# A change to a kernel

A Trainium2 kernel in raw Bass. Each change is traced through the code before it is run; then its result is given, and at the end why.

## The inputs

From the reference program:

~~~python
kernel_name = 'mk_early_fusion_d1_tok_img1024_r4_e53ca8'
~~~

The reference program's inputs, by name, type and shape:

~~~text
x: float32 [16, 3, 96, 96]
txt: float32 [16, 32, 256]
L0_tok_cls_token: float32 [1, 1, 256]
L0_tok_cls_pos_embedding: float32 [1, 1, 256]
L0_tok_ln1_g: float32 [768]
L0_tok_ln1_b: float32 [768]
L0_tok_W: float32 [768, 256]
L0_tok_bias: float32 [256]
L0_tok_ln2_g: float32 [256]
L0_tok_ln2_b: float32 [256]
L0_attn_wq: float32 [256, 256]
L0_attn_wk: float32 [256, 256]
L0_attn_wv: float32 [256, 256]
L0_attn_wo: float32 [256, 256]
L0_ffn_gate_w: float32 [8, 256]
L0_ffn_beta: float32 [8]
L0_ffn_gate_proj_w: float32 [8, 256, 512]
L0_ffn_up_proj_w: float32 [8, 256, 512]
L0_ffn_down_proj_w: float32 [8, 512, 256]
L0_ffn_shared_gate_w: float32 [1, 256, 512]
L0_ffn_shared_up_w: float32 [1, 256, 512]
L0_ffn_shared_down_w: float32 [1, 512, 256]
~~~

## The kernel

This version passes the check below. Parts that the changes do not touch are left out, as marked.

~~~python
from contextlib import ExitStack
import numpy as np
import concourse.bass as bass
from concourse import mybir
F32 = mybir.dt.float32
BF16 = mybir.dt.bfloat16
I32 = mybir.dt.int32
ALU = mybir.AluOpType
ACT = mybir.ActivationFunctionType
AX_X = mybir.AxisListType.X
P = 128
B = 16
C, IMG, PS = 3, 96, 16
HP = IMG // PS
NPATCH = HP * HP
PD = C * PS * PS
PDC = PD // P
TXT = 32
S = 1 + NPATCH + TXT
D = 256
DC = D // P
NH, HD = 16, 16
HPT = P // HD
TOK = B * S
PAIRS = B // 2
PT = 96
NPT = B * NPATCH // PT
E, M, K = 8, 512, 2
MC = M // P
NT = -(-TOK // P)
LAST = TOK - (NT - 1) * P
NB = (K * TOK + E * (P - 1)) // P
# ... lines 33 to 37 left out
def shape_constants():
# ... lines 39 to 53 left out
    ident = np.eye(P, dtype=f)
    causal = np.where(np.arange(S)[None] > np.arange(S)[:, None], FAR, 0.0).astype(f)
    before = (np.arange(P)[:, None] < np.arange(P)[None]).astype(f)
    first = np.tile(E - np.arange(E, dtype=f), NT)
# ... lines 58 to 62 left out
    rows = np.concatenate([first, steps, lower, blocks])
# ... lines 64 to 66 left out
class Chain:
    def __init__(self, eng, sem):
        self.eng, self.sem, self.base, self.n = eng, sem, 0, 0
    def enter(self, round_, per):
        self.start, self.per = self.n, per
        self.base = round_ * per
    def leave(self, rounds):
        assert self.n - self.start == self.per, (self.n - self.start, self.per)
        self.n = self.start + rounds * self.per
        self.base = 0
# ... lines 77 to 80 left out
def build(nc, a, out):
    ctx = ExitStack()
    with ctx:
        def sb(name, shape, dt=F32):
            return ctx.enter_context(nc.sbuf_tensor(name, shape, dt))
        def sem(name):
            return ctx.enter_context(nc.semaphore(name))
# ... lines 88 to 92 left out
        h1_d = nc.dram_tensor("h1_d", [TOK, D], F32).ap()
# ... lines 94 to 103 left out
        ident = sb("ident", [P, P])
        identb = sb("identb", [P, P], BF16)
        causalb = sb("causalb", [S, S], BF16)
        beforeb = sb("beforeb", [P, P], BF16)
        onesb = sb("onesb", [P, P], BF16)
        zero = sb("zero", [P, D])
        TE = NT * E
        NR = 2 * TE + E * E + NB * E
        route = sb("route", [P, NR + TE])
        beta = sb("beta", [P, E])
        cls = sb("cls", [1, 2 * D])
        stats = sb("stats", [P, 12])
        stats_all = sb("stats_all", [P, 6 * B])
        mv = sb("mv", [P, 2 * 2])
# ... lines 118 to 123 stand in the diff
        mx = sb("mx", [S, NH])
        rs = sb("rs", [S, NH])
# ... lines 126 to 132 stand in the diff
        csel = sb("csel", [P, K * NT])
        stream = sb("stream", [P, B * D])
        h_all = stream[0:S, :]
        acc = stream[:, 0:NT * D]
        class Arena:
            def __init__(self, name, words):
                self.whole, self.words, self.at = sb(name, [P, words]), words, 0
            def take(self, rows, words):
                part = self.whole[0:rows, self.at:self.at + words]
                self.at += words
                assert self.at <= self.words
                return part
            def again(self):
                self.at = 0
        early = Arena("early", 2 * PD + 3 * PDC * PT + 2 * D + NPT * D + 2 * PDC * D)
# ... lines 148 to 154 left out
        early.again()
        n_t = early.take(S, 2 * D)
        W2 = DC * 2 * S
        nT, qc, kc, qs, ks, qr, kr = (early.take(P, W2) for _ in range(7))
        VW = 2 * NH * (HD + 1)
# ... lines 160 to 166 stand in the diff
        late = Arena("late", max(DC * HPT * 2 * S + 3 * NH * S, NT * D + 5 * D + 4 * M, NPT * PD))
        xp = late.take(PT, NPT * PD)
        late.again()
        kbd = late.take(P, DC * HPT * 2 * S)
# ... lines 171 to 177 stand in the diff
        hb = late.take(P, M)
        hT = late.take(P, M)
        yb = [late.take(P, D) for _ in range(2)]
        late.again()
        gath = [[late.take(P, D) for _ in range(K)] for _ in range(3)]
        ps = ctx.enter_context(nc.psum_tensor("ps", [P, 8, 512], F32))
# ... lines 184 to 191 left out
        s_const = sem("const_made")
        s_zero = sem("zero_made")
        s_rows0 = sem("rows_cleared")
        xp_in = sems("xp_in", NPT)
# ... lines 196 to 214 left out
        shifted = sem("shifted")
        exp_done = sem("exp_done")
        probT_psum = sem("probT_psum")
        probT_ready = sem("probT_ready")
        v_done = sem("v_done")
        v_ready = sem("v_ready")
        pv_done = sem("pv_done")
        o_normed = sem("o_normed")
        oT_psum = sem("oT_psum")
        oT_ready = sem("oT_ready")
        wo_done = sem("wo_done")
        resid_done = sem("resid_done")
        moved = sem("moved")
        deviated = sem("deviated")
# ... lines 229 to 237 stand in the diff
        picked = sem("picked")
        c_ready = sem("c_ready")
        slots_ready = sem("slots_ready")
        scattered = sem("scattered")
        x_in = sems("x_in", 2)
        xT_psum = sem("xT_psum")
        xT_ready = sem("xT_ready")
        g_done = sem("g_done")
        u_done = sem("u_done")
        silu_done = sem("silu_done")
        h_ready = sem("h_ready")
# ... lines 249 to 261 left out
        def bc(ap, shape):
            return ap.broadcast_to(shape)
# ... lines 264 to 272 left out
        var_all = mv_all[:, :].rearrange("p (i k) -> p i k", k=2)[:, :, 1]
# ... lines 274 to 280 left out
        def _(sp):
            for i in range(NPT):
                sp.dma_start(xp[:, i * PD:(i + 1) * PD], a["patches"][i * PT:(i + 1) * PT, :]).then_inc(xp_in[i], 16)
                if i == 0:
                    sp.dma_start(ln1gb[:, :], a["ln1gb"]).then_inc(s_w1, 16)
                    sp.dma_start(ident[:, :], a["c_ident"]).then_inc(s_w1, 16)
            for i, n in enumerate(("bias", "ln2_g", "ln2_b")):
                sp.dma_start(rowp[:, i * D:(i + 1) * D], a[n].partition_broadcast(PT)).then_inc(s_c, 16)
            sp.dma_start(pe[:, :], a["c_pe"]).then_inc(s_c, 16)
            def store_patches(i, par):
                sp.wait_ge(patch_out, i + 1)
                sp.dma_start(patches_d[bass.ds(i * PT, PT), :], yt[par][:, :]).then_inc(patch_stored[par], 16)
# ... lines 293 to 295 left out
            for par in range(2):
                sp.wait_ge(patch_stored[par], 16 * (NPT // 2))
            sp.dma_start(h_all[1:1 + NPATCH, :].rearrange("p (b d) -> p b d", b=B),
                         patches_d.rearrange("(b p) d -> p b d", b=B)).then_inc(h_in, 16)
            gu_v = wgu[:, :].rearrange("p (e c x m) -> p e c x m", e=E + 1, c=DC, x=2)
            dn_v = wdn[:, :].rearrange("p (e c n) -> p e c n", e=E + 1, c=MC)
            for e in (E, *range(E)):
                for x, (all_w, shared) in enumerate((("gate_w", "sgate_w"), ("up_w", "sup_w"))):
                    src = a[shared][0] if e == E else a[all_w][e]
# ... lines 305 to 319 stand in the diff
                sp.dma_start(xin[par][:, :], rows_d[bass.ds(j * P, P), :]).then_inc(x_in[par], 16)
            sp.wait_ge(scattered, 16 * K * NT)
            load_x(0, 0, True)
            load_x(1, 1, True)
            rounds = (NB - 2) // 2
# ... lines 325 to 329 left out
            for t in range(NT):
                rows = P if t < NT - 1 else LAST
                sp.wait_ge(tile_out, t + 1)
                sp.dma_start(out[t * P:t * P + rows, :], acc[0:rows, t * D:(t + 1) * D]).then_inc(out_stored, 16)
            sp.wait_ge(out_stored, 16 * NT)
        @block.gpsimd
        def _(pool):
# ... lines 337 to 339 left out
            pool.dma_start(beforeb[:, :], a["c_before"]).then_inc(s_cb, 16)
            nc.gpsimd.memset(onesb[:, :], 1.0).then_inc(s_const, 1)
            def rope_pool(p, first=False):
# ... lines 343 to 347 left out
                nc.gpsimd.tensor_tensor(kr[:, :], kc[:, :], ks[:, :], ALU.add).then_inc(kr_ready, 1)
# ... lines 349 to 354 left out
            def patch_end(i, par):
# ... lines 356 to 358 left out
                nc.gpsimd.tensor_tensor(y, y, pe[:, bass.ds(i * D, D)], ALU.add).then_inc(patch_out, 1)
# ... lines 360 to 364 left out
            pool.wait_ge(h_in, 16)
            nc.gpsimd.memset(v_sb[:, :], 1.0).then_inc(s_const, 1)
            pool.wait_ge(s_w2, 16 * 9)
            rope_pool(0, True)
            with pool.Fori(1, PAIRS) as p:
# ... lines 370 to 375 stand in the diff
                rows = P if t < NT - 1 else LAST
                for k in range(K):
                    nc.gpsimd.indirect_dma_start(
                        out=rows_d, out_offset=bass.IndirectOffsetOnAxis(ap=slot[k][0:rows, t:t + 1], axis=0),
# ... lines 380 to 386 stand in the diff
                    pool.wait_ge(tile_out, t - 2)
                for k in range(K):
                    nc.gpsimd.indirect_dma_start(
                        out=gath[t % 3][k][0:rows, :], out_offset=None, in_=y_d,
                        in_offset=bass.IndirectOffsetOnAxis(ap=slot[k][0:rows, t:t + 1], axis=0)
                    ).then_inc(gathered[t % 3], 16)
        @block.scalar
        def _(act):
# ... lines 395 to 410 left out
            def deviation(count):
                act.wait_ge(moved, count)
                nc.scalar.activation(dev[0:PT, :], mv[0:PT, :].rearrange("p (i k) -> p i k", k=2)[:, :, 1], ACT.Sqrt,
                                     bias=eps[0:PT, :]).then_inc(deviated, 1)
# ... lines 415 to 432 left out
            for g, (b0, b1) in enumerate(GROUPS):
                act.wait_ge(image_moved, g + 1)
                nc.scalar.activation(dev_all[0:S, b0:b1], var_all[0:S, b0:b1], ACT.Sqrt,
                                     bias=eps[0:S, :]).then_inc(deviated, 1)
# ... lines 437 to 450 left out
            def expo(n, b):
                act.wait_ge(shifted, n + 1)
                nc.scalar.activation(prob[b][:, :], prob[b][:, :], ACT.Exp, scale=HD ** -0.5).then_inc(exp_done, 1)
            def probT_copies(n, first=False):
                for k in range(4):
                    act.wait_ge(probT_psum, n * 4 + (k + 1))
                    if not first:
                        act.wait_ge(pv_done, n * 4 + k - 3)
                    nc.scalar.activation(probT[:, k * QC:(k + 1) * QC], ps_pt[k % 2][0:S, :],
                                         ACT.Copy).then_inc(probT_ready, 1)
            def oT_copy(n, first=False):
# ... lines 462 to 464 left out
                nc.scalar.activation(oT[:, :], ps_oT, ACT.Copy).then_inc(oT_ready, 1)
            def slot_even(p, parity, before=True, following=True):
                n = p * 2
                if before:
                    probT_copies(n - 1)
                if following:
                    nT_copy(p + 1)
# ... lines 472 to 481 stand in the diff
            act.wait_ge(s_const, 2)
            act.wait_ge(s_zero, 1)
            act.dma_start(rows_d.rearrange("(j p) d -> p j d", p=P),
                          bc(zero[:, :].unsqueeze(1), [P, NB, D])).then_inc(s_rows0, 16)
# ... lines 486 to 518 stand in the diff
                    act.wait_ge(y_stored[par], (j - (NT + par)) * 8)
                nc.scalar.activation(yb[par][:, :], ps[:, 6, 0:D], ACT.Copy).then_inc(y_ready, 1)
                act.wait_ge(y_ready, j + 1)
                act.dma_start(y_d[bass.ds((j - NT) * P, P), :], yb[par][:, :]).then_inc(y_stored[par], 16)
            def run(first, n):
# ... lines 524 to 537 stand in the diff
                        step(r * 2 + (first + 4 + o), 4 + o)
                for k in range(4 + 2 * rounds, n + 2):
# ... lines 540 to 545 stand in the diff
                pe_.wait_ge(x_normed, i + 1)
                if not first:
                    pe_.wait_ge(affine_done, i)
                for c in range(PDC):
                    ins = nc.tensor.transpose(ps[:, c // 3, (c % 3) * PT:(c % 3 + 1) * PT],
# ... lines 551 to 623 left out
            def pv_of(n, b, k, parity):
                pe_.wait_ge(probT_ready, n * 4 + k + 1)
                for h in range(k * QH, (k + 1) * QH):
                    at = (b * NH + h) * (HD + 1)
# ... lines 628 to 635 left out
            def wo_of(n, first=False):
                pe_.wait_ge(oT_ready, n + 1)
                if not first:
                    pe_.wait_ge(resid_done, n)
# ... lines 640 to 643 left out
            def context(n, b, pair, parity, first=False, output=True, out_first=False, nT_next=None):
# ... lines 645 to 647 left out
                pe_.wait_ge(v_ready, pair + 1)
                if output:
                    wo_of(n - 1, out_first)
                if not first:
                    pe_.wait_ge(oT_ready, n)
                pv_of(n, b, 0, parity)
                probT_of(n, b, 2)
                pv_of(n, b, 1, parity)
                probT_of(n, b, 3)
                if nT_next is not None:
# ... lines 658 to 676 stand in the diff
            pe_.wait_ge(s_w2, 16 * 9)
            pe_.wait_ge(s_cb, 16 * 3)
            pe_.wait_ge(patch_read, NPT)
            nT_of(0)
            qk_of(0)
            v_of(0)
            scores(0, 0, True)
            pe_.wait_ge(v_ready, 1)
# ... lines 685 to 729 stand in the diff
                for c in range(DC):
                    ins = nc.tensor.transpose(ps[:, 4, c * P:(c + 1) * P], xin[par][:, c * P:(c + 1) * P], ident[:, :])
                ins.then_inc(xT_psum, 1)
            def gate_up(j, par, e, first):
                pe_.wait_ge(xT_ready, j + 1)
                if not first:
                    pe_.wait_ge(h_ready, j - 1)
                for x, done in enumerate((g_done, u_done)):
                    for c in range(DC):
                        at = (c * 2 + x) * M
                        ins = nc.tensor.matmul(ps[:, 2 * par + x, :], xT[:, c * P:(c + 1) * P],
                                               wgu[:, bass.ds(e * (DC * 2 * M) + at, M)],
                                               start=(c == 0), stop=(c == DC - 1))
                    ins.then_inc(done, 1)
            def h_transpose(j):
                pe_.wait_ge(h_ready, j + 1)
                pe_.wait_ge(hT_ready, j)
                for c in range(MC):
                    ins = nc.tensor.transpose(ps[:, 5, c * P:(c + 1) * P], hb[:, c * P:(c + 1) * P], ident[:, :])
                ins.then_inc(hT_psum, 1)
# ... lines 750 to 761 left out
            def run(first, n):
                def x_T(j, k):
                    if first:
                        x_transpose(j, k % 2, (j - (first + k % 2)) * 8 + 16)
                def full(j, k, t=True, g=True, h=True, d=True):
                    if t:
                        x_T(j + 1, k + 1)
                    if g:
                        gate_up(j, (first + k) % 2, expert_of(j, first), first == 0 and k < 2)
                    if h:
# ... lines 772 to 785 stand in the diff
            pe_.wait_ge(slots_ready, 2)
            run(NT, NB)
        @block.vector
        def _(dve):
            link = Chain(dve, dve_step)
            def moments(src, rows, width, st, out_mv):
                half = width // 512 + 1
                w = width // half
                for i in range(half):
                    ins = nc.vector.bn_stats(st[0:rows, 6 * i:6 * i + 6], src[:, i * w:(i + 1) * w])
                link(ins)
                return nc.vector.bn_aggr(out_mv, st[0:rows, 0:6 * half])
            def normed(dst, src, mean, inv):
# ... lines 799 to 805 stand in the diff
                                  bc(ln1gb[:, PDC:].unsqueeze(2), [P, PDC, PT])).then_inc(ln1b_ready, 1)
            for par in range(2):
                dve.wait_ge(xp_in[par], 16)
                ins = moments(xp[:, par * PD:(par + 1) * PD], PT, PD, stats, mv[0:PT, 2 * par:2 * par + 2])
                if par == 0:
                    link(ins)
            ins.then_inc(moved, 1)
            nc.vector.tensor_tensor(wgain.rearrange("p (c n) -> p c n", c=PDC), wpatch.rearrange("p (c n) -> p c n", c=PDC),
                                    bc(ln1gb[:, 0:PDC].unsqueeze(2), [P, PDC, D]), ALU.mult).then_inc(gained, 1)
            dve.wait_ge(deviated, 1)
            link(nc.vector.reciprocal(rstd[0:PT, :], dev[0:PT, :]))
            for par in range(2):
                normed(xn[par], xp[:, par * PD:(par + 1) * PD], mv[0:PT, 2 * par:2 * par + 1], rstd[0:PT, par:par + 1]).then_inc(x_normed, 1)
# ... lines 819 to 821 left out
            nc.vector.tensor_tensor(pe.rearrange("p (t d) -> p t d", t=NPT), pe.rearrange("p (t d) -> p t d", t=NPT),
                                    bc(rowp[:, 2 * D:3 * D].unsqueeze(1), [PT, NPT, D]), ALU.add).then_inc(pe_made, 1)
            dve.wait_ge(s_cls, 32)
            nc.vector.tensor_tensor(cls[0:1, 0:D], cls[0:1, 0:D], cls[0:1, D:2 * D], ALU.add).then_inc(s_clsadd, 1)
# ... lines 826 to 885 left out
            def shift(n, b, first=False):
                if not first:
                    dve.wait_ge(probT_psum, n * 4 - 4)
                nc.vector.tensor_tensor(prob[b][:, :].rearrange("p (g h k) -> p g h k", g=4, h=QH), ps_s,
                                        bc(mx_v.unsqueeze(3), [S, 4, QH, S]), ALU.subtract).then_inc(shifted, 1)
# ... lines 891 to 895 left out
            def norm_o(n, first=False):
                dve.wait_ge(pv_done, n * 4 + 4)
# ... lines 898 to 900 left out
                    dve.wait_ge(oT_psum, n)
                nc.vector.tensor_tensor(on[:, :].rearrange("p (h d) -> p h d", h=NH), o_v[:, :, 0:HD],
                                        bc(rs[:, :].unsqueeze(2), [S, NH, HD]), ALU.mult).then_inc(o_normed, 1)
            def resid(n):
# ... lines 905 to 918 stand in the diff
                if not first:
                    resid(n - 2)
                shift(n, 1, first)
                if following:
                    spread(p + 1)
                norm_o(n - 1, first)
                if ln:
                    ln_pair(p + 2)
# ... lines 927 to 934 left out
            rope_dve(0, True)
            ln_pair(1)
            spread(0, True)
            row_max(0)
# ... lines 939 to 973 stand in the diff
            def te(ap):
# ... lines 975 to 1036 stand in the diff
            def run(first, n):
# ... lines 1038 to 1058 stand in the diff
                dve.wait_ge(gathered[t % 3], 32 * (t // 3 + 1))
                g = gath[t % 3]
                link(nc.vector.scalar_tensor_tensor(out=acc[0:rows, at], in0=g[0][0:rows, :], scalar=csel[0:rows, t:t + 1],
                                                    in1=acc[0:rows, at], op0=ALU.mult, op1=ALU.add))
                nc.vector.scalar_tensor_tensor(out=acc[0:rows, at], in0=g[1][0:rows, :],
                                               scalar=csel[0:rows, NT + t:NT + t + 1],
                                               in1=acc[0:rows, at], op0=ALU.mult, op1=ALU.add).then_inc(tile_out, 1)
# ... lines 1066 to 1096 left out
~~~

## The check

Each version is built for the chip and then run in the instruction-level simulator with its race detector on. The run must end, and the outputs must be finite and agree with the reference within bounds. A version can fail by a data race, a semaphore race, a deadlock, NaN or inf, wrong values, a read of memory that it has not written, or a refusal by the build. The simulator fills memory that was never written with NaN and refuses most reads of bytes that still belong to an earlier tile. The race detector takes semaphore waits and drains, with what follows from them, as order. Queue order serves between TensorE's matmuls and transposes, except in the row-tile case below; on another engine it does not order a compute instruction's write after an earlier compute instruction's read, whatever the distance. It also counts as data races, when nothing orders them, two engines on one PSUM bank and 32-partition quadrant, reads included; two matmuls from different row tiles of one tiling mode into one bank and quadrant; and two Pool instructions in which different Q7 cores both read or both write the same 16 partitions, the cores being counted from each operand's start partition. A wait on an engine's compute instruction covers its earlier compute instructions. Most reads of SBUF or PSUM bytes last written under another tensor's name are refused, padding included.

## Change 1, to the kernel above

~~~diff
--- before.py
+++ after.py
@@ -118,6 +118,8 @@
         dev = sb("dev", [P, 2])
         rstd = sb("rstd", [P, 2])
         mv_all = sb("mv_all", [P, 2 * B])
+        mean_t = sb("mean_t", [P, NT])
+        var_t = sb("var_t", [P, NT])
         dev_all = sb("dev_all", [P, B])
         rstd_all = sb("rstd_all", [P, B])
         eps = sb("eps", [P, 1])
@@ -126,7 +128,7 @@
         m12z = sb("m12z", [P, 2 * TE - E], BF16)
         m12 = m12z[:, TE - E:]
         rsm = sb("rsm", [P, 6 * NT])
-        nb = sb("nb", [P, 4 * E])
+        nb = sb("nb", [P, 3 * E])
         eidf = sb("eidf", [P, NB])
         eid = sb("eid", [P, NB], I32)
         slot = [sb(f"slot{i}", [P, NT], I32) for i in range(K)]
@@ -160,7 +162,8 @@
         v_sb = early.take(S, 2 * VW)
         on = early.take(S, D)
         oT = early.take(P, DC * S)
-        m_all = early.take(P, NT * D)
+        mT_all = early.take(P, NT * D)
+        mc = early.take(P, D)
         lg = early.take(P, TE)
         rt = early.take(P, 6 * TE)
         wide = early.take(P, NB * E)
@@ -171,7 +174,7 @@
         prob = [late.take(S, NH * S) for _ in range(2)]
         probT = late.take(S, NH * S)
         late.again()
-        xT_all = late.take(P, NT * D)
+        m_all = late.take(P, NT * D)
         xin = [late.take(P, D) for _ in range(2)]
         xT = late.take(P, D)
         sg = [late.take(P, M) for _ in range(2)]
@@ -229,9 +232,11 @@
         image_moved = sem("image_moved")
         h1_stored = sem("h1_stored")
         h1_in = sem("h1_in")
+        centred = sem("centred")
+        mT_psum = sem("mT_psum")
+        mT_ready = sem("mT_ready")
+        tile_rstd = sem("tile_rstd")
         m_ready = sem("m_ready")
-        rT_psum = sem("rT_psum")
-        rT_ready = sem("rT_ready")
         logits_done = sem("logits_done")
         chosen = sem("chosen")
         ranked = sem("ranked")
@@ -305,15 +310,23 @@
                     sp.dma_start(gu_v[:, e, :, x, :], src.rearrange("(c p) m -> p c m", p=P)).then_inc(s_w3, 16)
                 src = a["sdown_w"][0] if e == E else a["down_w"][e]
                 sp.dma_start(dn_v[:, e, :, :], src.rearrange("(c p) n -> p c n", p=P)).then_inc(s_w3, 16)
-            with sp.Fori(0, PAIRS) as p:
+            def store_h1(n):
+                sp.wait_ge(resid_done, n + 1)
+                sp.dma_start(h1_d[bass.ds(n * S, S), :], h_all[:, bass.ds(n * D, D)]).then_inc(h1_stored, 16)
+            def load_h1(t, images, rows=P):
+                sp.wait_ge(h1_stored, images * 16)
+                sp.dma_start(acc[0:rows, bass.ds(t * D, D)], h1_d[bass.ds(t * P, rows), :]).then_inc(h1_in, 16)
+            store_h1(0)
+            store_h1(1)
+            load_h1(0, 2)
+            with sp.Fori(1, PAIRS - 1) as p:
                 for b in range(2):
-                    n = p * 2 + b
-                    sp.wait_ge(resid_done, n + 1)
-                    sp.dma_start(h1_d[bass.ds(n * S, S), :], h_all[:, bass.ds(n * D, D)]).then_inc(h1_stored, 16)
-            sp.wait_ge(h1_stored, 16 * B)
-            sp.dma_start(acc[:, 0:(NT - 1) * D].rearrange("p (t d) -> p t d", t=NT - 1),
-                         h1_d[0:(NT - 1) * P, :].rearrange("(t p) d -> p t d", p=P)).then_inc(h1_in, 16)
-            sp.dma_start(acc[0:LAST, (NT - 1) * D:], h1_d[(NT - 1) * P:TOK, :]).then_inc(h1_in, 16)
+                    store_h1(p * 2 + b)
+                load_h1(p, p * 2 + 2)
+            for b in range(2):
+                store_h1(B - 2 + b)
+                sp.wait_ge(h1_in, 16 * (NT - 2 + b))
+                load_h1(NT - 2 + b, B - 1 + b, (P, LAST)[b])
             def load_x(j, par, first=False):
                 if not first:
                     sp.wait_ge(xT_psum, j - 1)
@@ -370,6 +383,15 @@
                 link.enter(p - 1, 1)
                 rope_pool(p)
                 link.leave(PAIRS - 1)
+            pool.wait_ge(tile_rstd, 1)
+            pool.wait_ge(probT_psum, 4 * B)
+            pool.wait_ge(pv_done, 4 * B)
+            for t in range(NT):
+                rows = P if t < NT - 1 else LAST
+                at = slice(t * D, (t + 1) * D)
+                nc.gpsimd.tensor_scalar(m_all[0:rows, at], acc[0:rows, at], mean_t[0:rows, t:t + 1],
+                                        rstd_all[0:rows, t:t + 1], ALU.subtract, ALU.mult).then_inc(m_ready, 1)
+            pool.wait_ge(m_ready, NT)
             pool.wait_ge(slots_ready, 2)
             pool.wait_ge(s_rows0, 16)
             for t in range(NT):
@@ -380,7 +402,7 @@
                         in_=m_all[0:rows, t * D:(t + 1) * D], in_offset=None).then_inc(scattered, 16)
             for par in range(2):
                 pool.wait_ge(y_stored[par], 16 * ((NB + 1 - par) // 2))
-            pool.wait_ge(xT_ready, NT)
+            pool.wait_ge(scattered, 16 * K * NT)
             for t in range(NT):
                 rows = P if t < NT - 1 else LAST
                 if t >= 3:
@@ -472,10 +494,15 @@
                 expo(n, 0)
                 if before:
                     oT_copy(n - 1)
-            def slot_odd(p, parity, first=False, following=True):
+            def mT_copy(t):
+                act.wait_ge(mT_psum, t + 1)
+                nc.scalar.activation(mT_all[:, bass.ds(t * D, D)], ps[:, 4, 0:D], ACT.Copy).then_inc(mT_ready, 1)
+            def slot_odd(p, parity, first=False, following=True, tile=True):
                 n = p * 2 + 1
                 probT_copies(n - 1, first)
                 expo(n, 1)
+                if tile:
+                    mT_copy(p - 2)
                 if following:
                     v_copy(p + 1, parity, first)
                 oT_copy(n - 1, first)
@@ -486,33 +513,30 @@
             nT_copy(0, True)
             v_copy(0, 0, True)
             slot_even(0, 0, before=False)
-            slot_odd(0, 1, first=True)
-            with act.Fori(1, PAIRS - 1) as p:
+            slot_odd(0, 1, first=True, tile=False)
+            slot_even(1, None)
+            slot_odd(1, 0, tile=False)
+            with act.Fori(2, PAIRS - 1) as p:
                 slot_even(p, None)
                 slot_odd(p, (p + 1) % 2)
             slot_even(PAIRS - 1, None, following=False)
             slot_odd(PAIRS - 1, None, following=False)
             probT_copies(B - 1)
+            mT_copy(NT - 3)
             oT_copy(B - 1)
-            act.wait_ge(moved, NPT + 2)
-            nc.scalar.activation(dev_all[:, 0:NT], var_all[:, 0:NT], ACT.Sqrt, bias=eps[:, :]).then_inc(deviated, 1)
-            for t in range(NT):
-                act.wait_ge(rT_psum, t + 1)
-                nc.scalar.activation(xT_all[:, t * D:(t + 1) * D], ps[:, t % 2, 0:D], ACT.Copy).then_inc(rT_ready, 1)
-            act.wait_ge(picked, 1)
-            nc.scalar.activation(csel[:, :], rsm[:, 4 * NT:6 * NT], ACT.Sigmoid).then_inc(c_ready, 1)
             def xT_copy(j, shared):
                 act.wait_ge(u_done, j)
                 if shared:
-                    nc.scalar.activation(xT[:, :], xT_all[:, bass.ds(j * D, D)], ACT.Copy).then_inc(xT_ready, 1)
+                    nc.scalar.activation(xT[:, :], mT_all[:, bass.ds(j * D, D)], ACT.Copy).then_inc(xT_ready, 1)
                 else:
                     act.wait_ge(xT_psum, j - (NT - 1))
                     nc.scalar.activation(xT[:, :], ps[:, 4, 0:D], ACT.Copy).then_inc(xT_ready, 1)
-            def silu(j, par, first):
+            def silu(j, par, first, shared):
                 act.wait_ge(g_done, j + 1)
                 if not first:
                     act.wait_ge(h_ready, j - 1)
-                nc.scalar.activation(sg[par][:, :], ps[:, 2 * par, :], ACT.Silu).then_inc(silu_done, 1)
+                scale = rstd_all[:, bass.ds(j, 1)] if shared else 1.0
+                nc.scalar.activation(sg[par][:, :], ps[:, 2 * par, :], ACT.Silu, scale=scale).then_inc(silu_done, 1)
             def y_copy(j, par, first):
                 act.wait_ge(d_done, j + 1)
                 if not first:
@@ -524,14 +548,28 @@
                 shared = first == 0
                 def step(j, k, t=True, g=True, d=True):
                     if g:
-                        silu(j, (first + k) % 2, shared and k < 2)
+                        silu(j, (first + k) % 2, shared and k < 2, shared)
                     if t:
                         xT_copy(j + 1, shared)
                     if d and not shared:
                         y_copy(j - 2, k % 2, k < 4)
-                xT_copy(first, shared)
-                for k in range(4):
-                    step(first + k, k, d=k >= 2)
+                if shared:
+                    xT_copy(0, True)
+                    mT_copy(NT - 2)
+                    xT_copy(1, True)
+                    mT_copy(NT - 1)
+                    act.wait_ge(moved, NPT + 2)
+                    nc.scalar.activation(dev_all[:, 0:NT], var_t[:, :], ACT.Sqrt, bias=eps[:, :]).then_inc(deviated, 1)
+                    act.wait_ge(tile_rstd, 1)
+                    silu(0, 0, True, True)
+                    xT_copy(2, True)
+                    silu(1, 1, True, True)
+                    step(2, 2)
+                    step(3, 3)
+                else:
+                    xT_copy(first, shared)
+                    for k in range(4):
+                        step(first + k, k, d=k >= 2)
                 rounds = (n - 5) // 2
                 with act.Fori(0, rounds) as r:
                     for o in range(2):
@@ -540,6 +578,8 @@
                     step(first + k, k, t=k + 1 < n, g=k < n)
             run(0, NT)
             run(NT, NB)
+            act.wait_ge(picked, 1)
+            nc.scalar.activation(csel[:, :], rsm[:, 4 * NT:6 * NT], ACT.Sigmoid).then_inc(c_ready, 1)
         @block.tensor
         def _(pe_):
             def patch_transpose(i, par, first=False):
@@ -658,19 +698,27 @@
                     nT_of(*nT_next)
                 pv_of(n, b, 2, parity)
                 pv_of(n, b, 3, parity)
+            def mT_of(t):
+                pe_.wait_ge(centred, t + 1)
+                for c in range(DC):
+                    ins = nc.tensor.transpose(ps[:, 4, c * P:(c + 1) * P], mc[:, c * P:(c + 1) * P], ident[:, :])
+                ins.then_inc(mT_psum, 1)
             def slot_even(p, parity, following=True):
                 n = p * 2
                 scores(p, 0)
+                pe_.wait_ge(v_ready, p + 1)
                 context(n - 1, 1, p - 1, parity, nT_next=(p + 1, n - 1) if following else None)
                 if following:
                     qk_of(p + 1)
                 oT_of(n - 1)
-            def slot_odd(p, parity, following=True, first=False):
+            def slot_odd(p, parity, following=True, first=False, tile=True):
                 n = p * 2 + 1
                 scores(p, 1)
                 if following:
                     pe_.wait_ge(rope_in, p + 2)
                 context(n - 1, 0, p, parity, first=first, output=not first)
+                if tile:
+                    mT_of(p - 2)
                 if following:
                     v_of(p + 1, None if first else n - 1)
                 oT_of(n - 1)
@@ -685,45 +733,38 @@
             nT_of(1)
             pe_.wait_ge(rope_in, 1)
             qk_of(1)
-            slot_odd(0, 0, first=True)
-            with pe_.Fori(1, PAIRS - 1) as p:
+            slot_odd(0, 0, first=True, tile=False)
+            slot_even(1, 0)
+            slot_odd(1, 1, tile=False)
+            with pe_.Fori(2, PAIRS - 1) as p:
                 slot_even(p, (p + 1) % 2)
                 slot_odd(p, p % 2)
             slot_even(PAIRS - 1, (PAIRS - 2) % 2, following=False)
             slot_odd(PAIRS - 1, (PAIRS - 1) % 2, following=False)
+            pe_.wait_ge(mT_ready, NT - 3)
             context(B - 1, 1, PAIRS - 1, (PAIRS - 1) % 2)
+            mT_of(NT - 3)
             oT_of(B - 1)
             wo_of(B - 1)
-            pe_.wait_ge(resid_done, B)
-            pe_.wait_ge(s_const, 2)
             ps_lg = ps[:, 7, 0:NT * E]
+            ps_rank = ps[:, 7, P:P + TE]
+            ps_count = ps[:, 7, 2 * P:2 * P + E]
             def logits(t):
-                pe_.wait_ge(rT_ready, t + 1)
+                pe_.wait_ge(mT_ready, t + 1)
                 for c in range(DC):
-                    ins = nc.tensor.matmul(ps_lg[:, t * E:(t + 1) * E], xT_all[:, t * D + c * P:t * D + (c + 1) * P],
+                    ins = nc.tensor.matmul(ps_lg[:, t * E:(t + 1) * E], mT_all[:, t * D + c * P:t * D + (c + 1) * P],
                                            wgate[:, c * E:(c + 1) * E], start=(c == 0), stop=(c == DC - 1))
                 ins.then_inc(logits_done, 1)
-            for t in range(NT):
-                pe_.wait_ge(m_ready, t + 1)
-                if t >= 2:
-                    pe_.wait_ge(rT_ready, t - 1)
-                for c in range(DC):
-                    ins = nc.tensor.transpose(ps[:, t % 2, c * P:(c + 1) * P],
-                                              m_all[:, t * D + c * P:t * D + (c + 1) * P], ident[:, :])
-                ins.then_inc(rT_psum, 1)
-                if t >= 1:
-                    logits(t - 1)
-            logits(NT - 1)
-            pe_.wait_ge(chosen, 1)
-            ps_rank = ps[:, 7, 128:128 + NT * E]
-            nc.tensor.matmul(ps_rank, beforeb[:, :], m12[:, :], start=True, stop=False)
-            for s in range(1, NT):
-                ins = nc.tensor.matmul(ps_rank, onesb[:, :], m12z[:, TE - (s + 1) * E:2 * TE - (s + 1) * E],
-                                       start=False, stop=(s == NT - 1))
-            for t in range(NT):
-                ins = nc.tensor.matmul(ps[:, 7, 256:256 + E], onesb[:, :], m12[:, t * E:(t + 1) * E],
-                                       start=(t == 0), stop=(t == NT - 1))
-            ins.then_inc(ranked, 1)
+            def ranks():
+                pe_.wait_ge(chosen, 1)
+                nc.tensor.matmul(ps_rank, beforeb[:, :], m12[:, :], start=True, stop=False)
+                for s in range(1, NT):
+                    nc.tensor.matmul(ps_rank, onesb[:, :], m12z[:, TE - (s + 1) * E:2 * TE - (s + 1) * E],
+                                     start=False, stop=(s == NT - 1))
+                for t in range(NT):
+                    ins = nc.tensor.matmul(ps_count, onesb[:, :], m12[:, t * E:(t + 1) * E],
+                                           start=(t == 0), stop=(t == NT - 1))
+                ins.then_inc(ranked, 1)
             def x_transpose(j, par, n_in):
                 pe_.wait_ge(x_in[par], n_in)
                 pe_.wait_ge(xT_ready, j)
@@ -772,14 +813,35 @@
                         h_transpose(j - 1)
                     if d:
                         down(j - 2, expert_of(j - 2, first))
-                x_T(first, 0)
-                full(first, 0, h=False, d=False)
-                full(first + 1, 1, d=False)
-                rounds = (n - 3) // 2
+                if first == 0:
+                    pe_.wait_ge(oT_ready, B)
+                    for t in range(NT - 3):
+                        logits(t)
+                    pe_.wait_ge(shifted, B)
+                    gate_up(0, 0, E, True)
+                    pe_.wait_ge(mT_ready, NT - 2)
+                    mT_of(NT - 2)
+                    logits(NT - 3)
+                    gate_up(1, 1, E, True)
+                    pe_.wait_ge(mT_ready, NT - 1)
+                    mT_of(NT - 1)
+                    logits(NT - 2)
+                    logits(NT - 1)
+                    h_transpose(0)
+                    pe_.wait_ge(resid_done, B)
+                    full(2, 2)
+                    ranks()
+                    peeled = 3
+                else:
+                    x_T(first, 0)
+                    full(first, 0, h=False, d=False)
+                    full(first + 1, 1, d=False)
+                    peeled = 2
+                rounds = (n - 1 - peeled) // 2
                 with pe_.Fori(0, rounds) as r:
                     for o in range(2):
-                        full(r * 2 + (first + 2 + o), 2 + o)
-                for k in range(2 + 2 * rounds, n + 2):
+                        full(r * 2 + (first + peeled + o), peeled + o)
+                for k in range(peeled + 2 * rounds, n + 2):
                     full(first + k, k, t=k + 1 < n, g=k < n, h=k - 1 < n)
             pe_.wait_ge(s_w3, 16 * 3 * (E + 1))
             run(0, NT)
@@ -799,7 +861,7 @@
                 return nc.vector.tensor_scalar(dst, src, mean, inv, ALU.subtract, ALU.mult)
             nc.vector.memset(eps[:, :], EPS)
             nc.vector.memset(m12z[:, 0:TE - E], 0.0)
-            link(nc.vector.memset(mv_all[:, :], 1.0))
+            link(nc.vector.memset(var_t[:, :], 1.0))
             nc.vector.memset(zero[:, :], 0.0).then_inc(s_zero, 1)
             dve.wait_ge(s_w1, 16 * 3)
             nc.vector.tensor_copy(ln1b.rearrange("p (c n) -> p c n", c=PDC),
@@ -905,14 +967,33 @@
                 dve.wait_ge(wo_done, n + 1)
                 h = h_all[:, bass.ds(n * D, D)]
                 nc.vector.tensor_tensor(h, ps_wo, h, ALU.add).then_inc(resid_done, 1)
-            def slot_even(p, following=True):
+            def tile_stats(t, rows=P):
+                dve.wait_ge(h1_in, t * 16 + 16)
+                link(nc.vector.bn_stats(stats[0:rows, 0:6], acc[0:rows, bass.ds(t * D, D)]))
+            def tile_centre(t, rows=P, free=None):
+                link(nc.vector.bn_aggr(mv[0:rows, 0:2], stats[0:rows, 0:6]))
+                nc.vector.tensor_copy(mean_t[0:rows, bass.ds(t, 1)], mv[0:rows, 0:1])
+                ins = nc.vector.tensor_copy(var_t[0:rows, bass.ds(t, 1)], mv[0:rows, 1:2])
+                if rows < P:
+                    ins.then_inc(moved, 1)
+                if free is not None:
+                    dve.wait_ge(mT_psum, free)
+                if rows < P:
+                    link(nc.vector.memset(mc[64:P, :], 0.0))
+                nc.vector.tensor_scalar(mc[0:rows, :], acc[0:rows, bass.ds(t * D, D)], mv[0:rows, 0:1], None,
+                                        ALU.subtract).then_inc(centred, 1)
+            def slot_even(p, following=True, tile=True):
                 n = p * 2
                 row_max(n)
                 resid(n - 2)
                 shift(n, 0)
                 norm_o(n - 1)
+                if tile:
+                    tile_stats(p - 2)
                 if following:
                     rope_dve(p + 1)
+                if tile:
+                    tile_centre(p - 2)
             def slot_odd(p, following=True, ln=True, first=False):
                 n = p * 2 + 1
                 row_max(n)
@@ -939,35 +1020,29 @@
             shift(0, 0, True)
             rope_dve(1)
             slot_odd(0, first=True)
-            with dve.Fori(1, PAIRS - 2) as p:
-                link.enter(p - 1, 4)
+            slot_even(1, tile=False)
+            slot_odd(1)
+            with dve.Fori(2, PAIRS - 2) as p:
+                link.enter(p - 2, 6)
                 slot_even(p)
                 slot_odd(p)
-                link.leave(PAIRS - 3)
+                link.leave(PAIRS - 4)
             slot_even(PAIRS - 2)
             slot_odd(PAIRS - 2, ln=False)
             slot_even(PAIRS - 1, following=False)
             slot_odd(PAIRS - 1, following=False, ln=False)
             resid(B - 2)
+            tile_stats(NT - 3)
+            tile_centre(NT - 3, free=NT - 3)
             norm_o(B - 1)
             resid(B - 1)
-            dve.wait_ge(h1_in, 32)
-            for t in range(NT):
-                rows = P if t < NT - 1 else LAST
-                ins = nc.vector.bn_stats(stats_all[0:rows, 6 * t:6 * t + 6], acc[0:rows, t * D:(t + 1) * D])
-            link(ins)
-            for t in range(NT):
-                rows = P if t < NT - 1 else LAST
-                ins = nc.vector.bn_aggr(mv_all[0:rows, 2 * t:2 * t + 2], stats_all[0:rows, 6 * t:6 * t + 6])
-            ins.then_inc(moved, 1)
+            tile_stats(NT - 2)
+            tile_centre(NT - 2, free=NT - 2)
+            tile_stats(NT - 1, LAST)
+            tile_centre(NT - 1, LAST, free=NT - 1)
             dve.wait_ge(deviated, NPT + 2 + len(GROUPS))
-            link(nc.vector.reciprocal(rstd_all[:, 0:NT], dev_all[:, 0:NT]))
-            link(nc.vector.memset(m_all[64:P, (NT - 1) * D:], 0.0))
-            for t in range(NT):
-                rows = P if t < NT - 1 else LAST
-                at = slice(t * D, (t + 1) * D)
-                normed(m_all[0:rows, at], acc[0:rows, at], mv_all[0:rows, 2 * t:2 * t + 1],
-                       rstd_all[0:rows, t:t + 1]).then_inc(m_ready, 1)
+            nc.vector.reciprocal(rstd_all[:, 0:NT], dev_all[:, 0:NT]).then_inc(tile_rstd, 1)
+            dve.wait_ge(tile_rstd, 1)
             r_first, r_steps = route[:, 0:TE], route[:, TE:2 * TE]
             r_lower, r_blocks = route[:, 2 * TE:2 * TE + E * E], route[:, 2 * TE + E * E:NR]
             r_valid = route[:, NR:NR + TE]
@@ -975,62 +1050,73 @@
                 return ap.rearrange("p (t e) -> p t e", e=E)
             biased, eq, wt, one, two, tmp = (rt[:, i * TE:(i + 1) * TE] for i in range(6))
             top = rsm[:, 0:NT]
-            dve.wait_ge(logits_done, NT)
-            link(nc.vector.tensor_copy(lg[:, :], ps[:, 7, 0:TE]))
-            link(nc.vector.tensor_tensor(te(biased), te(lg[:, :]), bc(beta[:, :].unsqueeze(1), [P, NT, E]), ALU.add))
-            for sel in (one, two):
+            nblk, base, upto = (nb[:, i * E:(i + 1) * E] for i in range(3))
+            def scaled_logits():
+                dve.wait_ge(logits_done, NT)
+                link(nc.vector.tensor_tensor(te(lg[:, :]), te(ps[:, 7, 0:TE]),
+                                             bc(rstd_all[:, 0:NT].unsqueeze(2), [P, NT, E]), ALU.mult))
+                link(nc.vector.tensor_tensor(te(biased), te(lg[:, :]), bc(beta[:, :].unsqueeze(1), [P, NT, E]), ALU.add))
+            def choose(sel, last=False):
                 link(nc.vector.tensor_reduce(top, te(biased), AX_X, ALU.max))
                 link(nc.vector.tensor_tensor(te(eq), te(biased), bc(top.unsqueeze(2), [P, NT, E]), ALU.is_equal))
                 link(nc.vector.tensor_tensor(wt, eq, r_first, ALU.mult))
                 link(nc.vector.tensor_reduce(top, te(wt), AX_X, ALU.max))
                 link(nc.vector.tensor_tensor(te(sel), te(r_first), bc(top.unsqueeze(2), [P, NT, E]), ALU.is_equal))
-                link(nc.vector.scalar_tensor_tensor(out=biased, in0=sel, scalar=-3.0e38, in1=biased,
-                                                    op0=ALU.mult, op1=ALU.add))
-            link(nc.vector.tensor_tensor(tmp, one, two, ALU.add))
-            nc.vector.tensor_tensor(m12[:, :], tmp, r_valid, ALU.mult).then_inc(chosen, 1)
-            dve.wait_ge(chosen, 1)
-            for i, sel in enumerate((one, two)):
-                link(nc.vector.tensor_tensor(tmp, sel, lg[:, :], ALU.mult))
-                ins = nc.vector.tensor_reduce(rsm[:, (4 + i) * NT:(5 + i) * NT], te(tmp), AX_X, ALU.add)
-                if i == 0:
-                    link(ins)
-            ins.then_inc(picked, 1)
-            dve.wait_ge(picked, 1)
-            dve.wait_ge(ranked, 1)
-            cnt, nblk, base, upto = (nb[:, i * E:(i + 1) * E] for i in range(4))
-            link(nc.vector.tensor_copy(cnt, ps[:, 7, 256:256 + E]))
-            en = wide[:, 0:TE].rearrange("p (e s) -> p e s", e=E)
-            link(nc.vector.tensor_tensor(en, bc(cnt.unsqueeze(2), [P, E, NT]),
-                                         r_steps.rearrange("p (e s) -> p e s", e=E), ALU.is_gt))
-            link(nc.vector.tensor_reduce(nblk, en, AX_X, ALU.add))
-            ee = wide[:, 0:E * E].rearrange("p (e s) -> p e s", e=E)
-            link(nc.vector.tensor_tensor(ee, bc(nblk.unsqueeze(1), [P, E, E]),
-                                         r_lower.rearrange("p (e s) -> p e s", e=E), ALU.mult))
-            link(nc.vector.tensor_reduce(base, ee, AX_X, ALU.add))
-            link(nc.vector.tensor_tensor(upto, base, nblk, ALU.add))
-            be = wide[:, :].rearrange("p (j e) -> p j e", e=E)
-            link(nc.vector.tensor_tensor(be, r_blocks.rearrange("p (j e) -> p j e", e=E),
-                                         bc(upto.unsqueeze(1), [P, NB, E]), ALU.is_ge))
-            link(nc.vector.tensor_reduce(eidf[:, :], be, AX_X, ALU.add))
-            nc.vector.tensor_scalar(eid[:, :], eidf[:, :], float(E - 1), None, ALU.min).then_inc(slots_ready, 1)
-            link(nc.vector.tensor_scalar(upto, base, float(P), None, ALU.mult))
-            link(nc.vector.tensor_tensor(te(wt), te(ps[:, 7, 128:128 + TE]), bc(upto.unsqueeze(1), [P, NT, E]), ALU.add))
-            for i, sel in enumerate((one, two)):
-                link(nc.vector.tensor_tensor(tmp, sel, wt, ALU.mult))
-                link(nc.vector.tensor_reduce(rsm[:, (2 + i) * NT:(3 + i) * NT], te(tmp), AX_X, ALU.add))
-            nc.vector.tensor_copy(slot[0][:, :], rsm[:, 2 * NT:3 * NT])
-            nc.vector.tensor_copy(slot[1][:, :], rsm[:, 3 * NT:4 * NT]).then_inc(slots_ready, 1)
-            def h_mult(j, par):
+                if last:
+                    link(nc.vector.tensor_tensor(tmp, one, two, ALU.add))
+                    nc.vector.tensor_tensor(m12[:, :], tmp, r_valid, ALU.mult).then_inc(chosen, 1)
+                else:
+                    link(nc.vector.scalar_tensor_tensor(out=biased, in0=sel, scalar=-3.0e38, in1=biased,
+                                                        op0=ALU.mult, op1=ALU.add))
+            def expert_blocks():
+                dve.wait_ge(ranked, 1)
+                en = wide[:, 0:TE].rearrange("p (e s) -> p e s", e=E)
+                link(nc.vector.tensor_tensor(en, bc(ps[:, 7, 2 * P:2 * P + E].unsqueeze(2), [P, E, NT]),
+                                             r_steps.rearrange("p (e s) -> p e s", e=E), ALU.is_gt))
+                link(nc.vector.tensor_reduce(nblk, en, AX_X, ALU.add))
+                ee = wide[:, 0:E * E].rearrange("p (e s) -> p e s", e=E)
+                link(nc.vector.tensor_tensor(ee, bc(nblk.unsqueeze(1), [P, E, E]),
+                                             r_lower.rearrange("p (e s) -> p e s", e=E), ALU.mult))
+                link(nc.vector.tensor_reduce(base, ee, AX_X, ALU.add))
+                link(nc.vector.tensor_tensor(upto, base, nblk, ALU.add))
+                be = wide[:, :].rearrange("p (j e) -> p j e", e=E)
+                link(nc.vector.tensor_tensor(be, r_blocks.rearrange("p (j e) -> p j e", e=E),
+                                             bc(upto.unsqueeze(1), [P, NB, E]), ALU.is_ge))
+                link(nc.vector.tensor_reduce(eidf[:, :], be, AX_X, ALU.add))
+                nc.vector.tensor_scalar(eid[:, :], eidf[:, :], float(E - 1), None, ALU.min).then_inc(slots_ready, 1)
+            def token_slots():
+                link(nc.vector.tensor_scalar(upto, base, float(P), None, ALU.mult))
+                link(nc.vector.tensor_tensor(te(wt), te(ps[:, 7, P:P + TE]), bc(upto.unsqueeze(1), [P, NT, E]), ALU.add))
+                for i, sel in enumerate((one, two)):
+                    link(nc.vector.tensor_tensor(tmp, sel, wt, ALU.mult))
+                    link(nc.vector.tensor_reduce(rsm[:, (2 + i) * NT:(3 + i) * NT], te(tmp), AX_X, ALU.add))
+                nc.vector.tensor_copy(slot[0][:, :], rsm[:, 2 * NT:3 * NT])
+                nc.vector.tensor_copy(slot[1][:, :], rsm[:, 3 * NT:4 * NT]).then_inc(slots_ready, 1)
+            def chosen_logits():
+                for i, sel in enumerate((one, two)):
+                    link(nc.vector.tensor_tensor(tmp, sel, lg[:, :], ALU.mult))
+                    ins = nc.vector.tensor_reduce(rsm[:, (4 + i) * NT:(5 + i) * NT], te(tmp), AX_X, ALU.add)
+                    if i == 0:
+                        link(ins)
+                ins.then_inc(picked, 1)
+            def h_mult(j, par, shared):
                 dve.wait_ge(silu_done, j + 1)
                 dve.wait_ge(u_done, j + 1)
                 dve.wait_ge(hT_psum, j)
-                nc.vector.tensor_tensor(hb[:, :], sg[par][:, :], ps[:, 2 * par + 1, :], ALU.mult).then_inc(h_ready, 1)
+                if shared:
+                    ins = nc.vector.scalar_tensor_tensor(out=hb[:, :], in0=ps[:, 2 * par + 1, :],
+                                                         scalar=rstd_all[:, bass.ds(j, 1)], in1=sg[par][:, :],
+                                                         op0=ALU.mult, op1=ALU.mult)
+                else:
+                    ins = nc.vector.tensor_tensor(hb[:, :], sg[par][:, :], ps[:, 2 * par + 1, :], ALU.mult)
+                ins.then_inc(h_ready, 1)
             def hT_copy(j):
                 dve.wait_ge(hT_psum, j + 1)
                 dve.wait_ge(d_done, j)
                 nc.vector.tensor_copy(hT[:, :], ps[:, 5, :]).then_inc(hT_ready, 1)
             def shared_y(j):
                 dve.wait_ge(d_done, j + 1)
+                dve.wait_ge(m_ready, j + 1)
                 rows = LAST if isinstance(j, int) and j == NT - 1 else P
                 at = acc[0:rows, bass.ds(j * D, D)]
                 nc.vector.tensor_tensor(at, ps[0:rows, 6, 0:D], at, ALU.add).then_inc(y_ready, 1)
@@ -1038,21 +1124,37 @@
                 shared = first == 0
                 def step(j, k, g=True, h=True, d=True):
                     if g:
-                        h_mult(j, (first + k) % 2)
+                        h_mult(j, (first + k) % 2, shared)
                     if h:
                         hT_copy(j - 1)
                     if d and shared:
                         shared_y(j - 2)
-                step(first, 0, h=False, d=False)
-                step(first + 1, 1, d=False)
-                rounds = (n - 2) // 2
+                if shared:
+                    step(0, 0, h=False, d=False)
+                    scaled_logits()
+                    choose(one)
+                    step(1, 1, d=False)
+                    choose(two, last=True)
+                    step(2, 2)
+                    expert_blocks()
+                    step(3, 3)
+                    token_slots()
+                    step(4, 4)
+                    chosen_logits()
+                    peeled = 5
+                else:
+                    step(first, 0, h=False, d=False)
+                    step(first + 1, 1, d=False)
+                    peeled = 2
+                rounds = (n - peeled) // 2
                 with dve.Fori(0, rounds) as r:
                     for o in range(2):
-                        step(r * 2 + (first + 2 + o), 2 + o)
-                for k in range(2 + 2 * rounds, n + 2):
+                        step(r * 2 + (first + peeled + o), peeled + o)
+                for k in range(peeled + 2 * rounds, n + 2):
                     step(first + k, k, g=k < n, h=k - 1 < n)
             run(0, NT)
             run(NT, NB)
+            dve.wait_ge(c_ready, 1)
             for t in range(NT):
                 rows = P if t < NT - 1 else LAST
                 at = slice(t * D, (t + 1) * D)
~~~

### Trace

1. Hunks in order.
- mean_t and var_t added (9 columns each); nb shrinks to 3*E.
- Early arena: mT_all takes m_all's place, mc added. Late arena: m_all takes xT_all's place at word 0.
- Semaphores: centred, mT_psum, mT_ready, tile_rstd in; rT_* out.
- SP stores images and reloads acc tile by tile.
- Pool makes m_all and waits on scattered before the gathers.
- ACT: mT_copy in slot_odd, Silu scaled by rstd, csel moved to the end.
- PE: mT_of on bank 4, a v_ready wait in slot_even, logits and ranks woven into run(0, NT).
- DVE: tile_stats, tile_centre, routing split between steps, link count 6, m_ready and c_ready waits.

2. Constants: S=69, TOK=1104, NT=9, LAST=80, NB=25, TE=72. Early takes are 512+1932+1088+256+138+2304+256+72+432+200=7190 words, against a declared 8384. Late is 5632 words; m_all covers 0:2304, xin to 2816, xT to 3072, sg to 4096, hb to 4608, hT to 5120, yb to 5632. Space holds.

3. Does a reload destroy an image still needed? Tile t lands in columns of image t once 2t+2 images are stored (15 for tile 7, 16 for tile 8). Image t is among them, and its resid precedes its store. Rows also suffice: 69(2t+2) ≥ 128(t+1), and 15*69=1035 ≥ 1024. h1_stored waits always equal the number of stores issued so far, so partial increments cannot stand in.

4. Can h1_in be met by two loads in flight? The DMA page of the Trainium skill warns of exactly this sharing. tile_stats(t) sits in DVE slot_even(t+2), after resid(2t+2). load t+1 needs resid(2t+3), issued in slot_odd(t+2), after that wait. First trip: load 0 needs resid 1, waited at 16; load 1 needs resid 3. Tail: load 7 is behind `sp.wait_ge(h1_in, 16 * (NT - 2 + b))` = 112, load 8 behind 128. Each wait has one meaning.

5. Link counts. slot_even gains one link in tile_stats and one in tile_centre: 4 becomes 6. Fori(2, 6) is 4 rounds and leave(PAIRS - 4) is 4. Pair 1 is peeled with ln_pair(3) still called; p=2..5 calls ln_pair(4..7).

6. mc reuse in the loop with free=None. PE reads mc in mT_of(p-2) of slot_odd(p). DVE rewrites it in slot_even(p+1), after norm_o(2p+1) waits pv_done for context 2p+1, which PE issues later than mT_of(p-2). A wait on an engine's compute instruction covers its earlier compute instructions, so this is ordered. The tail uses mT_psum at 6, 7, 8. stats and mv are rewritten only behind later links: the next tile_stats link covers the mv reads.

7. Bank 4 during attention: does mT_of or mT_copy collide? The definitions of ps_pt and the other views are left out. The printed waits suggest ps_pt uses banks 4 and 5. mT_of follows pv_of(n, b, 3), which waits on all four probT_ready counts, so ACT has finished with ps_pt. The next probT writes are in slot_even(p+1), now behind `pe_.wait_ge(v_ready, p + 1)`; that v_copy follows mT_copy on ACT. Last trip: mT_of(5) in slot_odd(7) has no v_copy, and `pe_.wait_ge(mT_ready, NT - 3)` = 6 precedes context(15). v_of takes n-1, which equals the resid_done count for the preceding wo, suggesting it shares wo's bank rather than bank 4; its body is unseen. Nothing printed contradicts the order.

8. Bank 7 for logits(0..5): the only wait is `pe_.wait_ge(oT_ready, B)`, while resid(15) may still read ps_wo. Is ps_wo in bank 7? The view is left out. pv_of waits oT_ready n, which pairs ps_o with ps_oT; down, on bank 6, is held behind resid_done B. That fits wo in bank 6, and no printed line shows a conflict. Banks 0 to 3 wait for shifted B. h_transpose(0) on bank 5 waits h_ready 1, which follows resid(15) on DVE.

9. The handover as a cycle search.
- PE: gate_up(0) needs xT_ready 1; mT_of(7) needs mT_ready 7 and centred 8; gate_up(1) needs xT_ready 2; mT_of(8) needs mT_ready 8; logits(8) needs mT_ready 9.
- ACT: xT_copy(0); mT_copy(7); xT_copy(1) on u_done 1; mT_copy(8); moved 8; Sqrt; tile_rstd; silu(0); xT_copy(2); silu(1).
- DVE: tile_centre(8) increments moved, then needs mT_psum 8, which comes from mT_of(7); then deviated, reciprocal, h_mult(0), logits_done 9.
Each wait points backward. ranks needs chosen, issued after h_mult(1) and hT_copy(0), which need h_transpose(0) only. ranked then releases expert_blocks before h_mult(3), which needs gate_up(3), issued after ranks. No cycle.

10. Loop bounds. ACT: steps 2, 3, then 4..7 in two rounds, then silu(8). PE: peeled 3, (9-1-3)//2=2 rounds cover 3..6, the tail covers 7..10. DVE: peeled 5, rounds 2 cover 5..8, the tail does hT_copy(8), shared_y(7), shared_y(8). Bank and sg parity follow j throughout; the routed run keeps 11 rounds on PE and DVE.

11. ACT reads mT_all that ACT wrote. Tiles 0 to 5: probT_copies(15) waits on PE work issued after mT_ready 6. Tile 8: xT_copy(8) waits u_done 8, after PE waited mT_ready 9. Tiles 6 and 7 likewise. xT overlays prob[0], whose PE transposes ended before probT_psum 64, which ACT has awaited.

12. m_all on Pool overlays kbd and the start of prob[0]. Pool waits tile_rstd, probT_psum 64 and pv_done 64, covering scores, transposes and softmax writes. acc tiles have landed because DVE waited h1_in to 144 before tile_rstd. shared_y(j) rewrites acc only after m_ready j+1. The scatters wait m_ready 9; gath overlays m_all only after scattered 288. All Pool operands are SBUF and start at partition 0.

13. Unwritten bytes. var_t is set to 1.0, so rows 80 to 127 of tile 8 have a finite rstd; mean_t is read only on `rows`. mc rows 64:P are zeroed, linked, then 0:80 overwritten. The mv_all memset is gone, but the printed Sqrt reads only 0:S columns of images.

14. Arithmetic: gate becomes Silu(rstd*g), up is multiplied by rstd, logits by rstd before beta. Tokens are on output partitions, so a [P,1] scale is right; the ScalarE page states that scale may be a per-partition pointer. VectorE inputs include one PSUM tensor at most.

15. Removed waits. PE's s_const wait is covered through v_ready, since ACT awaited s_const 2. DVE's own chosen wait is replaced by ranked and links before tmp is rewritten. csel is written after picked and read after c_ready.

16. No fault is established. The riskiest new access is mT_of on bank 4 against the probT copies, closed by pv_of's probT_ready wait before it and the v_ready wait after it. The remaining doubt lies in the unseen PSUM views. The forecast is a pass.

Verdict before the run: it passes the check (chance of passing: 80 in 100).

### Result

The version passed the check.

## Why change 1 passed

A near version failed with a data race:

~~~text
RaceCondition: Single-core race (core 0)
READ(late) without proper synchronization with prior op WRITE(late) which is Pool instruction #68, but this READ is only synchronized with Pool instructions through #67. The current op is SDMA packets on SWDGE queue 0 (qPoolDynamic) engines 0,1,2,3,4,5,6,7,8,9,10,11,12,13,14,15 (#7 on engine 0).
[cut]
~~~

From that version to this one:

~~~diff
--- before.py
+++ after.py
@@ -392,4 +392,5 @@
                 nc.gpsimd.tensor_scalar(m_all[0:rows, at], acc[0:rows, at], mean_t[0:rows, t:t + 1],
                                         rstd_all[0:rows, t:t + 1], ALU.subtract, ALU.mult).then_inc(m_ready, 1)
+            pool.wait_ge(m_ready, NT)
             pool.wait_ge(slots_ready, 2)
             pool.wait_ge(s_rows0, 16)
~~~

One place that can break is Pool's handover from its `nc.gpsimd.tensor_scalar(m_all...` loop to the scatters that read `m_all`. Before the change DVE wrote `m_all` ahead of incrementing `slots_ready`, so `pool.wait_ge(slots_ready, 2)` covered those writes. Now Pool writes it, and the scatters' SWDGE packets read it. `pool.wait_ge(m_ready, NT)` holds them until all nine writes complete.

The near version lacks only that line. Its message names a Pool write of `late`, which holds `m_all`, and a read by packets on `qPoolDynamic`, ordered only "through #67". The second `slots_ready` increment comes in `token_slots`, after `step(2, 2)` and `step(3, 3)`; their `shared_y(0)` and `shared_y(1)` wait `m_ready` up to 2. So two tiles were already ordered by way of DVE, and likely #68 is tile 2's write, read by its first scatter; the message does not name the tile.

The deciding rule is in the check: the race detector takes semaphore waits and drains, with what follows from them, as order. The GPSIMD page of the Trainium skill says that an instruction's completion gates what waits on its semaphore, and does not hold back the next Pool instruction. The message shows that issuing both from Pool did not order them.

On a chip. No chip run of this version is shown, and a pass in the simulator leaves that open.

The trace in hindsight. The forecast was right. Step 12 decided it with "The scatters wait m_ready 9", but it did not ask what `slots_ready` alone would cover, and step 16 ranked bank 4 as the riskiest access instead.

Step 9 is false in "which need h_transpose(0) only": `h_mult(1)` also waits `silu_done` 2 and `u_done` 2; no cycle follows. Step 8 is false in "the only wait", since `logits(t)` also waits `mT_ready` t+1, and in "pv_of waits oT_ready n": the printed wait on `oT_ready` n stands in `context`, before its first `pv_of`. Step 13 is false in "reads only 0:S columns of images": `var_all[0:S, b0:b1]` takes partitions 0:S.

Steps 7 and 8 rested on left-out PSUM views. The pass settles, for this checker, their doubts over banks 4 and 7.

To carry over. When a buffer's writer moves to the engine that issues the DMAs reading it, check that a wait that covers every write's completion, or an explicit drain of that engine, stands before those DMAs; the older wait on the former writer may cover only some of them.
